# A change to a kernel

A Trainium2 kernel in Tile for eight cores. Each change is traced through the code before it is run; then its result is given, and at the end why.

## The inputs

From the reference program:

~~~python
kernel_name = 'mk_adj_resnorm_d4_adj_128_ca932c'
~~~

The reference program's inputs, by name, type and shape, before any split over the cores:

~~~text
x: bfloat16 [3327, 128]
adj: bfloat16 [3327, 3327]
L0_gnn_W: bfloat16 [128, 128]
L0_gnn_b: bfloat16 [128]
L1_gnn_Wq: bfloat16 [1024, 128]
L1_gnn_Wk: bfloat16 [1024, 128]
L1_gnn_Wv: bfloat16 [1024, 128]
L1_gnn_Wo: bfloat16 [128, 1024]
L2_gnn_W: bfloat16 [128, 128]
L2_gnn_b: bfloat16 [128]
L3_gnn_weight: bfloat16 [128, 128]
L3_gnn_att_src: bfloat16 [1, 128]
L3_gnn_att_dst: bfloat16 [1, 128]
~~~

## The kernel

This version passes the check below.

~~~python
import concourse.bass as bass
from concourse import mybir
from concourse.kernels.custom_comms.mesh import tile_mesh_allgather_device
from concourse.expressions import smin, smax
from concourse.masks import make_identity
F32 = mybir.dt.float32
BF = mybir.dt.bfloat16
AF = mybir.ActivationFunctionType
OP = mybir.AluOpType
AX = mybir.AxisListType
ET = mybir.EngineType
N = 3327
D = 128
NR = 416
PR = 104
Q = 4
T = 26
NB = 16
TOK = N * 8
GROUPS = [list(range(8))]
FLAT = 480000
SCALE = D ** -0.5
def input_shard_spec():
    return {}
def kernel(tc, ins, outs):
    nc = tc.nc
    x_d, adj_d = ins["x"], ins["adj"]
    out_d = outs[0]
    pid = nc.sync.partition_id()
    last = pid // 7
    start = nc.sync.snap(smin(pid * NR, N - NR))
    def dram(name, shape, dt=BF):
        return nc.dram_tensor(name, shape, dt)
    h0g = dram("h0g", [(8 * NR + 1) * D])
    eg = dram("eg", [8, 128, T * NR])
    flat = [dram(nm, [FLAT]) for nm in ("qf", "kf", "vf", "of")]
    yb, yg = dram("yb", [2 * D], F32), dram("yg", [9 * 2 * D], F32)
    h2g = dram("h2g", [(8 * NR + 1) * D])
    DW = D + 2
    h3g = dram("h3g", [(8 * NR + 1) * DW])
    def gather(dst, src, pattern=None, stream=None):
        tile_mesh_allgather_device(tc, dst, src, pattern, replica_groups=GROUPS, stream=stream)
    def gather_rows(g, own, width):
        dst = g[0:8 * NR * width].rearrange("(r p f) -> r p f", r=8, p=PR)
        gather(dst, own.rearrange("p q f -> p (q f)"), "R p f -> S R p f")
    from contextlib import ExitStack
    with ExitStack() as top:
        const = top.enter_context(tc.tile_pool(name="const", bufs=1))
        small = top.enter_context(tc.tile_pool(name="small", bufs=2))
        identb = const.tile([128, 128], BF, name="identb")
        make_identity(nc, identb[:])
        identf = const.tile([128, 128], F32, name="identf")
        make_identity(nc, identf[:])
        nc.scalar.preload_act_table_set("natural_log_exp_and_others")
        zrow = const.tile([1, 1024], BF, name="zrow")
        nc.vector.memset(zrow[:], 0.0)
        zrowf = const.tile([1, 256], F32, name="zrowf")
        nc.vector.memset(zrowf[:], 0.0)
        adjT = const.tile([128, T, NR + 1], BF, name="adjT")
        xT0 = const.tile([PR + 1, Q, D], F32, name="xres")
        r0 = const.tile([PR + 1, Q], F32, name="r0")
        r2 = const.tile([PR + 1, Q], F32, name="r2")
        w0T = const.tile([D, D], BF, name="w0T")
        b0 = const.tile([PR + 1, D], BF, name="b0")
        w2 = const.tile([D, D], BF, name="w2")
        b2 = const.tile([PR, D], BF, name="b2")
        w3n = const.tile([D, D], BF, name="w3n")
        w3T = const.tile([D, D], BF, name="w3T")
        att = const.tile([D, 2], BF, name="att")
        watt = const.tile([D, 2], BF, name="watt")
        watb = const.tile([D, 128], BF, name="watb")
        woT = const.tile([128, 8, D], BF, name="woT")
        def row_bcast(dst, src):
            nc.scalar.dma_start(out=dst, in_=src.rearrange("(o f) -> o f", o=1).to_broadcast([PR, D]))
        def layernorm(dst, src):
            P_ = src.shape[0]
            stats = small.tile([P_, Q, 6], F32, name="stats%d" % P_)
            mv = small.tile([P_, Q, 2], F32, name="mv%d" % P_)
            rstd = small.tile([P_, Q], F32, name="rstd%d" % P_)
            epst = small.tile([P_, Q], F32, name="epst%d" % P_)
            for q in range(Q):
                nc.vector.bn_stats(stats[:, q, :], src[:, q, :])
                nc.vector.bn_aggr(mv[:, q, :], stats[:, q, :])
            nc.vector.tensor_scalar(epst[:], mv[:, :, 1], 1e-5, None, OP.add)
            nc.scalar.activation(rstd[:], epst[:], AF.Ln)
            nc.scalar.activation(rstd[:], rstd[:], AF.Exp, scale=-0.5)
            for q in range(Q):
                nc.vector.tensor_scalar(dst[:, q, :], src[:, q, :], mv[:, q, 0:1], rstd[:, q:q + 1],
                                        OP.subtract, OP.mult)
        def load_gathered(dst, g, W=D):
            gf = g[:]
            nc.sync.dma_start(out=dst[0:112], in_=gf[0:2912 * W].rearrange("(p e) -> p e", p=112).rearrange("p (t f) -> p t f", t=T))
            nc.sync.dma_start(out=dst[112:128], in_=gf[2913 * W:3329 * W].rearrange("(p e) -> p e", p=16).rearrange("p (t f) -> p t f", t=T))
        def own_rows(flat_ap):
            return flat_ap.rearrange("(p q f) -> p q f", p=PR, q=Q)
        for g, W in ((h0g, D), (h2g, D), (h3g, DW)):
            nc.gpsimd.dma_start(out=g[8 * NR * W:(8 * NR + 1) * W].rearrange("(o f) -> o f", o=1), in_=zrow[:, 0:W])
        nc.gpsimd.dma_start(out=yg[8 * 256:9 * 256].rearrange("(o f) -> o f", o=1), in_=zrowf[:])
        for f in flat[0:3]:
            nc.gpsimd.dma_start(out=f[417 * 1024:418 * 1024].rearrange("(o f) -> o f", o=1), in_=zrow[:])
        for rr in (0, 1, 416, 417):
            nc.gpsimd.dma_start(out=flat[3][rr * 1024:(rr + 1) * 1024].rearrange("(o f) -> o f", o=1), in_=zrow[:])
        pe_ = top.enter_context(tc.tile_pool(name="ebuf", bufs=2))
        E0 = pe_.tile([128, T, NR], BF, name="E")
        NX = NR + 1
        PX = PR + 1
        RQ = [PR, PR, PR, PX]
        with tc.tile_pool(name="pa", bufs=1) as pa, tc.tile_pool(name="psa", bufs=1, space=bass.MemoryType.PSUM) as psa:
            adjn = pa.tile([PX, Q, N], BF, name="adjn")
            junk = pa.tile([PX, N], BF, name="junk")
            prev = nc.sync.snap(smax(start - 1, 0))
            asrc = adj_d[bass.ds(start, NR), :].rearrange("(p q) m -> p q m", q=Q)
            xo = pa.tile([PX, Q, D], BF, name="xo")
            nc.vector.memset(xo[:], 0.0)
            w0n = pa.tile([D, D], BF, name="w0n")
            nc.scalar.dma_start(out=w0n[:], in_=ins["L0_gnn_W"][:, :])
            nc.scalar.dma_start(out=b0[:], in_=ins["L0_gnn_b"][:].rearrange("(o f) -> o f", o=1).to_broadcast([PX, D]))
            nc.sync.dma_start(out=xo[0:PR], in_=x_d[bass.ds(start, NR), :].rearrange("(p q) f -> p q f", q=Q))
            for q in range(Q - 1):
                nc.sync.dma_start(out=adjn[0:PR, q, :], in_=asrc[:, q, :])
            nc.sync.dma_start(out=adjn[PR:PX, Q - 1, :], in_=adj_d[bass.ds(prev, 1), :])
            nc.sync.dma_start(out=adjn[0:PR, Q - 1, :], in_=asrc[:, Q - 1, :])
            nc.sync.dma_start(out=xo[PR:PX, Q - 1, :], in_=x_d[bass.ds(prev, 1), :])
            wn, wT = [], []
            for nm in ("Wk", "Wq", "Wv"):
                t_ = pa.tile([128, 8, D], BF, name="n" + nm)
                nc.sync.dma_start(out=t_[:], in_=ins["L1_gnn_" + nm][:, :].rearrange("(c p) f -> p c f", p=128))
                wn.append(t_)
                wT.append(pa.tile([D, 8, 128], BF, name="t" + nm))
            won = pa.tile([D, 1024], BF, name="won")
            nc.sync.dma_start(out=won[:], in_=ins["L1_gnn_Wo"][:, :])
            nc.sync.dma_start(out=b2[:], in_=ins["L2_gnn_b"][:].rearrange("(o f) -> o f", o=1).to_broadcast([PR, D]))
            nc.sync.dma_start(out=w2[:], in_=ins["L2_gnn_W"][:, :])
            nc.sync.dma_start(out=w3n[:], in_=ins["L3_gnn_weight"][:, :])
            nc.sync.dma_start(out=att[:, 0:1], in_=ins["L3_gnn_att_src"][0:1, :].rearrange("o f -> f o"))
            nc.sync.dma_start(out=att[:, 1:2], in_=ins["L3_gnn_att_dst"][0:1, :].rearrange("o f -> f o"))
            ms = ExitStack()
            ms.enter_context(tc.manual_schedule(engines={ET.PE, ET.Activation}))
            def bank(bufs=5):
                return psa.tile([128, 512], F32, name="big", bufs=bufs)
            def trs(dst, srcs, eng):
                k, m = srcs[0].shape[0], srcs[0].shape[1]
                pt = bank()[:].bitcast(BF)
                for i, s in enumerate(srcs):
                    nc.tensor.transpose(pt[0:m, i * 128:i * 128 + k], s, identb[0:k, 0:k])
                eng(dst, pt[0:m, 0:len(srcs) * 128].rearrange("m (n k) -> m n k", k=128)[:, :, 0:k])
            trs(w0T[:].unsqueeze(1), [w0n[:]], nc.vector.tensor_copy)
            xT = pa.tile([D, Q, PX], BF, name="xTb")
            trs(xT[:], [xo[:, q, :] for q in range(Q)], nc.vector.tensor_copy)
            rs = small.tile([PX, Q], F32, name="rs")
            nc.vector.memset(rs[:], 0.0)
            for q in range(Q):
                if q % 2 == 0:
                    nc.vector.reduce_sum(rs[0:RQ[q], q:q + 1], adjn[0:RQ[q], q, :], axis=AX.X)
                else:
                    nc.scalar.activation(junk[0:RQ[q]], adjn[0:RQ[q], q, :], AF.Copy, accum_out=rs[0:RQ[q], q:q + 1])
            nc.vector.tensor_scalar(rs[:], rs[:], 1.0, None, OP.add)
            lg = small.tile([PX, Q], F32, name="lg")
            lg2 = small.tile([PX, Q], F32, name="lg2")
            msk = small.tile([PX, Q], F32, name="msk")
            rsc = small.tile([PX, Q], F32, name="rsc")
            nc.vector.tensor_scalar(rsc[:], rs[:], 1e-18, None, OP.max)
            nc.vector.tensor_scalar(msk[:], rs[:], 0.0, None, OP.is_gt)
            nc.scalar.activation(lg[:], rsc[:], AF.Ln)
            nc.scalar.activation(r0[:], lg[:], AF.Exp, scale=-0.5)
            nc.vector.tensor_tensor(r0[:], r0[:], msk[:], OP.mult)
            nc.scalar.activation(lg2[:], rs[:], AF.Ln)
            nc.scalar.activation(r2[:], lg2[:], AF.Exp, scale=-0.5)
            h0 = pa.tile([PX, Q, D], BF, name="h0")
            ph = psa.tile([PX, Q, D], F32, name="pacc", bufs=2)
            for q in range(Q):
                nc.tensor.matmul(ph[:, q, :], xT[:, q, :], w0T[:], start=True, stop=True)
            hf = pa.tile([PX, Q, D], F32, name="hf")
            nc.vector.tensor_tensor(hf[:], ph[:], b0[:].unsqueeze(1).to_broadcast([PX, Q, D]), OP.add)
            nc.vector.tensor_tensor(h0[:], hf[:], r0[:].unsqueeze(2).to_broadcast([PX, Q, D]), OP.mult)
            gather_rows(h0g, h0[0:PR], D)
            nc.gpsimd.memset(adjT[:, T - 1, :], 0.0)
            nc.gpsimd.memset(E0[:, T - 1, :], 0.0)
            for t in range(T):
                np_ = 128 if t < T - 1 else 127
                if t % 2 == 0:
                    pt = bank()[:].bitcast(BF)
                o = (t % 2) * 512
                for q in range(Q):
                    nc.tensor.transpose(pt[0:np_, o + q * PR:o + q * PR + RQ[q]],
                                        adjn[0:RQ[q], q, t:t + 26 * (np_ - 1) + 1:26], identb[0:RQ[q], 0:RQ[q]])
                if t < T - 2 and t % 2 == 1:
                    nc.vector.tensor_copy(adjT[:, t - 1:t + 1, :], pt.rearrange("p (a e) -> p a e", a=2)[:, :, 0:NX])
                elif t >= T - 2:
                    nc.vector.tensor_copy(adjT[0:np_, t, :], pt[0:np_, o:o + NX])
            for i in range(3):
                trs(wT[i][:], [wn[i][:, c, :] for c in range(8)], nc.scalar.copy)
            trs(woT[:], [won[:, c * 128:(c + 1) * 128] for c in range(8)], nc.scalar.copy)
            trs(w3T[:].unsqueeze(1), [w3n[:]], nc.vector.tensor_copy)
            for t in range(0, T - 2, 3):
                nc.scalar.activation(E0[:, t:t + 3, :], adjT[:, t:t + 3, 0:NR], AF.Exp, scale=2.0)
            nc.scalar.activation(E0[:, T - 2, :], adjT[:, T - 2, 0:NR], AF.Exp, scale=2.0)
            nc.scalar.activation(E0[0:127, T - 1, :], adjT[0:127, T - 1, 0:NR], AF.Exp, scale=2.0)
            hg = pa.tile([128, T, D], BF, name="hg")
            load_gathered(hg, h0g)
            po = psa.tile([PX, Q, D], F32, name="pacc", bufs=2)
            for q in range(Q):
                for t in range(T):
                    nc.tensor.matmul(po[0:RQ[q], q, :], adjT[:, t, q * PR:q * PR + RQ[q]], hg[:, t, :],
                                     start=(t == 0), stop=(t == T - 1))
            y = pa.tile([PX, Q, D], F32, name="y")
            x1 = pa.tile([PX, Q, D], BF, name="x1bf")
            nc.vector.memset(y[:], 0.0)
            for q in range(Q):
                R = RQ[q]
                nc.vector.tensor_tensor(y[0:R, q], po[0:R, q], h0[0:R, q], OP.add)
                nc.vector.scalar_tensor_tensor(y[0:R, q], y[0:R, q], r0[0:R, q:q + 1], xo[0:R, q], OP.mult, OP.add)
            layernorm(xT0, y)
            nc.vector.tensor_copy(x1[:], xT0[:])
            x1T = pa.tile([D, Q, PX], BF, name="x1T")
            trs(x1T[:], [x1[:, q, :] for q in range(Q)], nc.vector.tensor_copy)
            bufs3 = []
            for i, fi in enumerate((1, 0, 2)):
                buf = pa.tile([PX, Q, 1024], BF, name="qkvbuf%d" % i)
                for q in range(Q):
                    R = RQ[q]
                    for hf_ in range(2):
                        pq = bank()
                        nc.tensor.matmul(pq[0:R], x1T[:, q, 0:R], wT[i][:, 4 * hf_:4 * hf_ + 4, :], start=True, stop=True)
                        if hf_ == 0:
                            nc.vector.tensor_copy(buf[0:R, q, 0:512], pq[0:R])
                        else:
                            nc.scalar.copy(buf[0:R, q, 512:1024], pq[0:R])
                eng = nc.sync if i < 2 else nc.scalar
                eng.dma_start(out=flat[fi][0:1024].rearrange("(o f) -> o f", o=1), in_=buf[PR:PX, Q - 1, :])
                eng.dma_start(out=flat[fi][1024:417 * 1024].rearrange("(p q f) -> p q f", p=PR, q=Q), in_=buf[0:PR])
            pw = psa.tile([128, 512], F32, name="pacc", bufs=2)
            nc.tensor.matmul(pw[:, 0:2], w3n[:], att[:], start=True, stop=True)
            nc.vector.tensor_copy(watt[:], pw[:, 0:2])
            nc.vector.tensor_copy(watb[:], pw[:, 1:2].to_broadcast([128, 128]))
            ms.close()
        off = nc.sync.snap(last * 1024 + 1024 - pid * 128)
        cc = [nc.sync.snap((pid + k) % 8) for k in range(8)]
        tok0 = [nc.sync.snap(off + smin(c * (NR * 8), (N - NR) * 8)) for c in cc]
        corr = const.tile([PR, Q, D], F32, name="corr")
        att_s = ExitStack()
        pb = att_s.enter_context(tc.tile_pool(name="pb", bufs=1, reuse_waits="tile"))
        kc = pb.tile([128, NB, 208], BF, name="kc")
        vc = pb.tile([128, NB, 208], BF, name="vc")
        qc = pb.tile([PR, 8, NB, 32], BF, name="qc")
        kp = pb.tile([128, T, 4, 32], BF, name="kp")
        qps = [pb.tile([PR, Q, 4, 32], BF, name="qp%d" % i) for i in range(4)]
        pk = att_s.enter_context(tc.tile_pool(name="kq", bufs=1, reuse_waits="tile"))
        KT = pk.tile([128, 4, T, 128], BF, name="KT")
        QT = pk.tile([128, 4, 2, NR], BF, name="QT")
        V = pk.tile([128, NB, T, 9], BF, name="V")
        O = pk.tile([PR, 8, NB, Q, 8], BF, name="O")
        pw_ = att_s.enter_context(tc.tile_pool(name="pw", bufs=4, reuse_waits="tile"))
        pss = att_s.enter_context(tc.tile_pool(name="pss", bufs=1, space=bass.MemoryType.PSUM, reuse_waits="tile"))
        def batches(f, o, b0_, nb, length):
            base = f[bass.ds(o, NB * TOK)].rearrange("(b z) -> b z", z=TOK)
            return base[b0_:b0_ + nb, 0:length]
        def load_kv(dst, f, g):
            a_ = f[bass.ds(off + 4 * g * TOK, 128 * 208)].rearrange("(p e) -> p e", p=128)
            src_ = bass.AP(a_.tensor, a_.offset, [(208, 128), (TOK, 4), (1, 208)], runtime_checks=a_.runtime_checks)
            nc.sync.dma_start(out=dst[:, 4 * g:4 * g + 4, :], in_=src_)
        def load_q(k):
            nc.sync.dma_start(out=qc[:, k], in_=batches(flat[0], tok0[k], 0, NB, NR * 8).rearrange("b (p e) -> p b e", p=PR))
        load_kv(kc, flat[1], 0)
        load_q(0)
        load_kv(vc, flat[2], 0)
        for g in range(1, 4):
            load_kv(kc, flat[1], g)
            load_kv(vc, flat[2], g)
        for k in range(1, 8):
            load_q(k)
        nc.gpsimd.memset(kp[:], 0.0)
        for qp in qps:
            nc.gpsimd.memset(qp[:], 0.0)
        nc.gpsimd.memset(V[:], 1.0)
        def pad_k(g, eng):
            eng.tensor_copy(kp[:, :, :, 0:8], kc[:, 4 * g:4 * g + 4, :].rearrange("p j (t h) -> p t j h", h=8))
        def pad_q(g, k, eng):
            eng.tensor_copy(qps[g][:, :, :, 0:8], qc[:, k, 4 * g:4 * g + 4, :].rearrange("p j (q h) -> p q j h", h=8))
        def tr_k(g, t, i, ps):
            nc.tensor.transpose(ps[:].bitcast(BF)[:, i * 128:(i + 1) * 128], kp[:, t].rearrange("p j e -> p (j e)"), identb[:])
        def ev_k(g, t0, n_, ps, eng):
            eng(KT[:, g, t0:t0 + n_, :], ps[:].bitcast(BF)[:, 0:n_ * 128].rearrange("p (n e) -> p n e", n=n_))
        def tr_q(g, k, q, ps):
            nc.tensor.transpose(ps[:].bitcast(BF)[:, q * PR:(q + 1) * PR],
                                qps[g][:, q].rearrange("p j e -> p (j e)"), identb[0:PR, 0:PR])
        def ev_q(g, k, ps, eng):
            eng(QT[:, g, k % 2, :], ps[:].bitcast(BF)[:, 0:NR])
        PIECE = 3
        LAG = 2
        S = [pss.tile([128, PIECE, 512], F32, name="S%d" % i) for i in range(2)]
        accs = [pss.tile([128, 512], F32, name="acc%d" % i) for i in range(2)]
        for a_ in accs:
            nc.vector.memset(a_[:], 0.0)
        Et = [E0] + [None] * 7
        QC = T * NR
        QB = 22
        WB = 492
        edge = [0]
        for b in range(QB):
            edge.append(edge[-1] + (WB if b < (QC - QB * (WB - 2)) // 2 else WB - 2))
        assert edge[-1] == QC
        def segments(b):
            x, end, out_ = edge[b], edge[b + 1], []
            while x < end:
                e = min(end, (x // NR + 1) * NR)
                out_.append((x // NR, x % NR, x % NR + e - x, x - edge[b]))
                x = e
            return out_
        segs = [segments(b) for b in range(QB)]
        items = [(qd, b, j) for qd in range(32) for b in range(QB) for j in range(4)]
        pieces = [items[i:i + PIECE] for i in range(0, len(items), PIECE)]
        L = len(pieces)
        hooks = {}
        def at(i, fn):
            hooks.setdefault(i, []).append(fn)
        def p0(qd):
            return 4 * QB * qd // PIECE
        def load_E(k):
            e_ = pe_.tile([128, T, NR], BF, name="E")
            nc.sync.dma_start(out=e_[:].rearrange("p t r -> p (t r)"),
                              in_=eg[bass.ds(cc[k], 1), :, :].rearrange("o p f -> (o p) f"))
            Et[k] = e_
        def qk(i):
            for u, (qd, b, j) in enumerate(pieces[i]):
                for t, n0, n1, o in segs[b]:
                    nc.tensor.matmul(S[i % 2][:, u, o:o + n1 - n0], KT[32 * j:32 * j + 8, qd % 4, t, :],
                                     QT[32 * j:32 * j + 8, qd % 4, qd // 4 % 2, n0:n1], start=True, stop=True)
        Pt = {}
        def ex(i):
            its = pieces[i]
            n_ = len(its)
            p_ = pw_.tile([128, PIECE, WB], BF, name="P")
            Pt[i] = p_
            nc.scalar.activation(p_[:, 0:n_, :], S[i % 2][:, 0:n_, 0:WB], AF.Exp, scale=SCALE)
            a = 0
            while a < n_:
                e = a
                while e < n_ and its[e][0:2] == its[a][0:2]:
                    e += 1
                qd, b, _ = its[a]
                w = edge[b + 1] - edge[b]
                er = Et[qd // 4][:].rearrange("p t n -> p (t n)")[:, edge[b]:edge[b + 1]]
                nc.vector.tensor_tensor(p_[:, a:e, 0:w], p_[:, a:e, 0:w], er.unsqueeze(1).to_broadcast([128, e - a, w]), OP.mult)
                a = e
        def fin_tr(qd, ev, q):
            nc.tensor.transpose(accs[qd % 2][:].bitcast(BF)[0:PR, q * 128:(q + 1) * 128], ev[:, q * PR:(q + 1) * PR], identb[:])
        def finish(qd):
            k, g = qd // 4, qd % 4
            fin = accs[qd % 2][:].bitcast(BF)
            f4 = fin[0:PR, 0:512].rearrange("p (q j e) -> p q j e", q=Q, e=32)
            rd = pw_.tile([PR, Q, 4, 1], F32, name="rd", bufs=2)
            nc.vector.reciprocal(rd[:], f4[:, :, :, 8:9])
            nc.vector.tensor_tensor(O[:, k, 4 * g:4 * g + 4].rearrange("p j q h -> p q j h"), f4[:, :, :, 0:8],
                                    rd[:].to_broadcast([PR, Q, 4, 8]), OP.mult)
            if k == 7:
                nc.sync.dma_start(out=batches(flat[3], tok0[k], 4 * g, 4, NR * 8).rearrange("b (p e) -> p b e", p=PR),
                                  in_=O[:, k, 4 * g:4 * g + 4].rearrange("p b q h -> p b (q h)"))
            elif g == 3:
                nc.sync.dma_start(out=batches(flat[3], tok0[k], 0, NB, NR * 8).rearrange("b (p e) -> p b e", p=PR),
                                  in_=O[:, k].rearrange("p b q h -> p b (q h)"))
        def av(i):
            p_ = Pt.pop(i)
            for u, (qd, b, j) in enumerate(pieces[i]):
                acc = accs[qd % 2]
                for t, n0, n1, o in segs[b]:
                    nc.tensor.matmul(acc[32 * j:32 * j + 9, n0:n1], V[:, 4 * (qd % 4) + j, t, :], p_[:, u, o:o + n1 - n0],
                                     start=(t == 0), stop=(t == T - 1 and n1 == NR))
                if b == QB - 1 and j == 3:
                    ev = pw_.tile([128, NR], BF, name="ev", bufs=2)
                    nc.vector.tensor_copy(ev[:], acc[:, 0:NR])
                    for q in range(Q):
                        at(i + LAG + 1 + q // 2, lambda qd=qd, ev=ev, q=q: fin_tr(qd, ev, q))
                    at(i + LAG + 2, lambda qd=qd: finish(qd))
        dve = nc.vector.tensor_copy
        for g in range(3):
            if g:
                at(p0(g), lambda g=g: pad_k(g + 1, nc.gpsimd))
                at(p0(g), lambda g=g: pad_q(g + 1, 0, nc.gpsimd))
            ps = accs[(g + 1) % 2]
            todo = [(lambda g=g, q=q, ps=ps: tr_q(g + 1, 0, q, ps)) for q in range(Q)]
            evs = {3: lambda g=g, ps=ps: ev_q(g + 1, 0, ps, dve)}
            for t0 in range(0, T, 4):
                n_ = min(4, T - t0)
                for i in range(n_):
                    todo.append(lambda g=g, t=t0 + i, i=i, ps=ps: tr_k(g + 1, t, i, ps))
                evs[len(todo) - 1] = lambda g=g, t0=t0, n_=n_, ps=ps: ev_k(g + 1, t0, n_, ps, dve)
            for n, fn in enumerate(todo):
                at(p0(g) + 6 + n * 22 // len(todo), fn)
                if n in evs:
                    at(p0(g) + 6 + n * 22 // len(todo), evs[n])
        for k in range(1, 8):
            for g in range(4):
                qd, sh = (4 * (k - 1) + g, 0) if k > 1 else (3, 4 * g)
                at(p0(qd) + 2 + sh, lambda g=g, k=k: pad_q(g, k, nc.gpsimd))
                for q in range(Q):
                    at(p0(qd) + 10 + sh + q, lambda g=g, k=k, qd=qd, q=q: tr_q(g, k, q, accs[(qd + 1) % 2]))
                at(p0(qd) + 13 + sh, lambda g=g, k=k, qd=qd: ev_q(g, k, accs[(qd + 1) % 2], dve))
        for k in range(1, 7):
            at(p0(4 * k), lambda k=k: load_E(k + 1))
        ex_ = {}
        def exch_load():
            oc = const.tile([16, 128], BF, name="oc")
            nc.sync.dma_start(out=oc[0:8], in_=flat[3][bass.ds(last * 1024, 1024)].rearrange("(c f) -> c f", c=8))
            nc.sync.dma_start(out=oc[8:16], in_=flat[3][416 * 1024:417 * 1024].rearrange("(c f) -> c f", c=8))
            ex_["oc"] = oc
        def exch_tr():
            pt = accs[0][:].bitcast(BF)
            nc.tensor.transpose(pt[:, 0:16], ex_["oc"][:], identb[0:16, 0:16])
            ocT = const.tile([128, 16], BF, name="ocT")
            nc.vector.tensor_copy(ocT[:], pt[:, 0:16])
            ex_["ocT"] = ocT
        def exch_z():
            for c in range(8):
                nc.tensor.matmul(accs[0][0:2, 128:256], ex_["ocT"][:, c::8], woT[:, c, :], start=(c == 0), stop=(c == 7))
            z = const.tile([2, D], F32, name="z")
            nc.vector.tensor_copy(z[:], accs[0][0:2, 128:256])
            nc.sync.dma_start(out=yb[:].rearrange("(o f) -> o f", o=2), in_=z[:])
            gather(yg[0:8 * 256], yb[:])
            nc.gpsimd.memset(corr[:], 0.0)
            nc.sync.dma_start(out=corr[PR - 1:PR, Q - 1, :], in_=yg[bass.ds((pid + 1) * 256, D)].rearrange("(o f) -> o f", o=1))
            nc.sync.dma_start(out=corr[0:1, 0, :], in_=yg[bass.ds((8 - last * 2) * 256 + D, D)].rearrange("(o f) -> o f", o=1))
            nc.vector.tensor_tensor(corr[:], corr[:], xT0[0:PR], OP.add)
        at(p0(29) + 6, exch_load)
        at(p0(29) + 16, exch_tr)
        at(p0(29) + 19, exch_z)
        def load_C():
            adjC = pe_.tile([128, T, NR], BF, name="E")
            nc.gpsimd.memset(adjC[:, T - 1, :], 0.0)
            acs = adj_d[:, bass.ds(start, NR)]
            nc.sync.dma_start(out=adjC[0:127], in_=acs[0:127 * T, :].rearrange("(p t) i -> p t i", t=T))
            nc.sync.dma_start(out=adjC[127:128, 0:T - 1], in_=acs[127 * T:N, :].rearrange("(o t) i -> o t i", o=1))
            ex_["adjC"] = adjC
        at(p0(28) + 5, load_C)
        pad_k(0, nc.vector)
        pad_q(0, 0, nc.gpsimd)
        for g in range(4):
            vcp = nc.gpsimd.tensor_copy(V[:, 4 * g:4 * g + 4, :, 0:8], vc[:, 4 * g:4 * g + 4, :].rearrange("p b (t h) -> p b t h", h=8))
            if g == 0:
                pad_q(1, 0, nc.gpsimd)
        with tc.manual_schedule(engines={ET.PE, ET.Activation}):
            for q in range(Q):
                tr_q(0, 0, q, accs[1])
            ev_q(0, 0, accs[1], nc.scalar.copy)
            for i in range(4):
                n_ = min(8, T - 8 * i)
                for a in range(n_):
                    tr_k(0, 8 * i + a, a, accs[i % 2])
                ev_k(0, 8 * i, n_, accs[i % 2], dve if i % 2 == 0 else nc.scalar.copy)
            pad_k(1, nc.gpsimd)
            with tc.issue_after(vcp.ins):
                gather(eg[:, :, :], E0[:].rearrange("p t r -> p (t r)"), "R p f -> S R p f", stream="e")
            load_E(1)
            qk(0)
            for i in range(L + LAG):
                if i + 1 < L:
                    qk(i + 1)
                if i < L:
                    ex(i)
                if i >= LAG:
                    av(i - LAG)
                for fn in hooks.pop(i, []):
                    fn()
            for i in sorted(hooks):
                for fn in hooks.pop(i):
                    fn()
        adjC = ex_["adjC"]
        att_s.close()
        with tc.tile_pool(name="pd", bufs=1, reuse_waits="tile") as pd, \
                tc.tile_pool(name="psd", bufs=2, space=bass.MemoryType.PSUM, reuse_waits="tile") as psa:
            def pacc():
                return psa.tile([128, 512], F32, name="pacc", bufs=3)
            def trq(dst, src, idn, dt, eng):
                pt = psa.tile([128, 8, 128], dt, name="ptr", bufs=3)
                for q in range(Q):
                    nc.tensor.transpose(pt[:, q, 0:PR], src[:, q, :], idn[0:PR, 0:PR])
                eng(dst, pt[:, 0:Q, 0:PR])
            def v4(t):
                return t[0:PR].rearrange("p (q f) -> p q f", q=Q)
            class LN:
                def __init__(self, name):
                    self.st = pd.tile([PR, Q, 6], F32, name="st" + name)
                    self.mv = pd.tile([PR, Q, 2], F32, name="mv" + name)
                    self.rs = pd.tile([PR, Q], F32, name="rs" + name)
                    self.ep = pd.tile([PR, Q], F32, name="ep" + name)
                def add(self, src, q):
                    nc.vector.bn_stats(self.st[:, q, :], src)
                    nc.vector.bn_aggr(self.mv[:, q, :], self.st[:, q, :])
                def close(self):
                    nc.vector.tensor_scalar(self.ep[:], self.mv[:, :, 1], 1e-5, None, OP.add)
                    nc.scalar.activation(self.rs[:], self.ep[:], AF.Ln)
                    nc.scalar.activation(self.rs[:], self.rs[:], AF.Exp, scale=-0.5)
                def apply(self, dst, src, q):
                    nc.vector.tensor_scalar(dst, src, self.mv[:, q, 0:1], self.rs[:, q:q + 1], OP.subtract, OP.mult)
            ones = pd.tile([128, 1], BF, name="ones")
            nc.vector.memset(ones[:], 1.0)
            onef = pd.tile([1, 1], F32, name="onef")
            nc.vector.memset(onef[:], 1.0)
            On = pd.tile([PR, Q, 1024], BF, name="On")
            nc.sync.dma_start(out=On[:], in_=flat[3][1024:417 * 1024].rearrange("(p q f) -> p q f", p=PR, q=Q))
            OT = pd.tile([128, Q, 8, PR], BF, name="OT")
            y = pd.tile([PR, Q, D], F32, name="y1")
            py = pacc()
            ln = LN("a")
            for q in range(Q):
                pt = psa.tile([128, 8, 128], BF, name="ptr", bufs=3)
                for c in range(8):
                    nc.tensor.transpose(pt[:, c, 0:PR], On[:, q, c * 128:(c + 1) * 128], identb[0:PR, 0:PR])
                (nc.vector.tensor_copy if q % 2 else nc.scalar.copy)(OT[:, q], pt[:, :, 0:PR])
            for q in range(Q):
                for c in range(8):
                    nc.tensor.matmul(v4(py)[:, q, :], OT[:, q, c, :], woT[:, c, :], start=(c == 0), stop=(c == 7))
                nc.vector.tensor_tensor(y[:, q], v4(py)[:, q], corr[:, q], OP.add)
                ln.add(y[:, q], q)
            ln.close()
            x2 = pd.tile([PR, Q, D], F32, name="x2")
            x2b = pd.tile([PR, Q, D], BF, name="x2b")
            for q in range(Q):
                ln.apply(x2b[:, q], y[:, q], q)
            for q in range(Q):
                ln.apply(x2[:, q], y[:, q], q)
            x2T = pd.tile([D, Q, PR], BF, name="x2T")
            trq(x2T[:], x2b, identb, BF, nc.vector.tensor_copy)
            ph = pacc()
            for q in range(Q):
                nc.tensor.matmul(v4(ph)[:, q, :], x2T[:, q, :], w2[:], start=True, stop=True)
            h2 = pd.tile([PR, Q, D], BF, name="h2")
            nc.vector.tensor_tensor(h2[:], v4(ph), r2[0:PR].unsqueeze(2).to_broadcast([PR, Q, D]), OP.mult)
            gather_rows(h2g, h2[:], D)
            hg = pd.tile([128, T, D], BF, name="hg2")
            load_gathered(hg, h2g)
            po = pacc()
            y2 = pd.tile([PR, Q, D], F32, name="y2")
            ln = LN("b")
            for q in range(Q):
                for t in range(T):
                    nc.tensor.matmul(v4(po)[:, q, :], adjT[:, t, q * PR:(q + 1) * PR], hg[:, t, :],
                                     start=(t == 0), stop=(t == T - 1))
                nc.vector.tensor_tensor(y2[:, q], v4(po)[:, q], h2[:, q], OP.add)
                nc.vector.scalar_tensor_tensor(y2[:, q], y2[:, q], r2[0:PR, q:q + 1], b2[:], OP.mult, OP.add)
                nc.vector.scalar_tensor_tensor(y2[:, q], y2[:, q], 0.0, x2[:, q], OP.max, OP.add)
                ln.add(y2[:, q], q)
            ln.close()
            x3 = pd.tile([PR, Q, D], F32, name="x3")
            x3b = pd.tile([PR, Q, D], BF, name="x3b")
            for q in range(Q):
                ln.apply(x3b[:, q], y2[:, q], q)
            x3T = pd.tile([D, Q, PR], BF, name="x3T")
            trq(x3T[:], x3b, identb, BF, nc.vector.tensor_copy)
            ph, pas = pacc(), pacc()
            for q in range(Q):
                nc.tensor.matmul(v4(ph)[:, q, :], x3T[:, q, :], w3T[:], start=True, stop=True)
                nc.tensor.matmul(pas[0:PR, q:q + 1], x3T[:, q, :], watt[:, 0:1], start=True, stop=True)
            H = pd.tile([PR, Q, DW], BF, name="H")
            nc.scalar.copy(H[:, :, 0:D], v4(ph))
            nc.vector.tensor_copy(H[:, :, D], pas[0:PR, 0:Q])
            nc.vector.tensor_tensor(H[:, :, D + 1], pas[0:PR, 0:Q], H[:, :, D], OP.subtract)
            gather_rows(h3g, H[:], DW)
            for q in range(Q):
                ln.apply(x3[:, q], y2[:, q], q)
            pad_ = pacc()
            nc.tensor.matmul(pad_[:, 0:NR], watb[:], x3T[:].rearrange("d q p -> d p q"), start=True, stop=True)
            Hg = pd.tile([128, T, DW], BF, name="Hg")
            load_gathered(Hg, h3g, DW)
            asf = pd.tile([128, T], F32, name="asf")
            nc.vector.tensor_tensor(asf[:], Hg[:, :, D], Hg[:, :, D + 1], OP.add)
            as2 = pd.tile([128, T], F32, name="as2")
            nc.vector.tensor_scalar(as2[:], asf[:], 0.2, None, OP.mult)
            pZ = psa.tile([128, 512], F32, name="pZ", bufs=1)
            pD = psa.tile([1, 512], F32, name="pD", bufs=1)
            for t0 in range(0, T, 2):
                e1 = pd.tile([128, 2, NR], BF, name="e1", bufs=3)
                e2 = pd.tile([128, 2, NR], BF, name="e2", bufs=3)
                t1 = pd.tile([128, 2, NR], BF, name="t1", bufs=3)
                t2 = pd.tile([128, 2, NR], BF, name="t2", bufs=3)
                for i in range(2):
                    nc.scalar.activation(e1[:, i], pad_[:, 0:NR], AF.Exp, bias=asf[:, t0 + i:t0 + i + 1], scale=1.0)
                    nc.scalar.activation(e2[:, i], pad_[:, 0:NR], AF.Exp, bias=as2[:, t0 + i:t0 + i + 1], scale=0.2)
                nc.vector.tensor_tensor(e1[:], e1[:], e2[:], OP.max)
                nc.vector.tensor_tensor(t1[:], e1[:], adjC[:, t0:t0 + 2, :], OP.mult)
                nc.vector.tensor_tensor(t2[:], t1[:], adjC[:, t0:t0 + 2, :], OP.mult)
                for i in range(2):
                    t = t0 + i
                    nc.tensor.matmul(pD[:, 0:NR], ones[:], t1[:, i], start=(t == 0), stop=(t == T - 1))
                    nc.tensor.matmul(pZ[:, 0:NR], Hg[:, t, 0:D], t2[:, i], start=(t == 0), stop=(t == T - 1))
            zT = pd.tile([128, NR], F32, name="zT")
            dT = pd.tile([1, NR], F32, name="dT")
            nc.scalar.copy(dT[:], pD[:, 0:NR])
            nc.vector.tensor_copy(zT[:], pZ[:, 0:NR])
            pd4 = pacc()
            for q in range(Q):
                nc.tensor.matmul(pd4[0:PR, q:q + 1], dT[:, q::Q], onef[:], start=True, stop=True)
            rd4 = pd.tile([PR, Q], F32, name="rd4")
            nc.vector.reciprocal(rd4[:], pd4[0:PR, 0:Q])
            y3 = pd.tile([PR, Q, D], F32, name="y3")
            pz4 = pacc()
            ln = LN("c")
            for q in range(Q):
                nc.tensor.transpose(v4(pz4)[:, q, :], zT[:, q::Q], identf[:])
                nc.vector.scalar_tensor_tensor(y3[:, q], v4(pz4)[:, q], rd4[:, q:q + 1], x3[:, q], OP.mult, OP.add)
                ln.add(y3[:, q], q)
            ln.close()
            x4 = pd.tile([PR, Q, D], BF, name="x4")
            for q in range(Q):
                ln.apply(x4[:, q], y3[:, q], q)
            ev8 = pd.tile([PR, 8, Q * D], BF, name="ev8")
            gather(ev8[:], x4[:].rearrange("p q f -> p (q f)"), "R p f -> S p R f")
            o3 = out_d[0:7 * NR, :].rearrange("(r p q) f -> p r (q f)", r=7, p=PR)
            nc.sync.dma_start(out=o3[:, 0:4], in_=ev8[:, 0:4])
            nc.scalar.dma_start(out=o3[:, 4:7], in_=ev8[:, 4:7])
            nc.sync.dma_start(out=out_d[N - NR + 4:N, :].rearrange("(p q) f -> p (q f)", q=Q), in_=ev8[1:PR, 7])
            nc.scalar.dma_start(out=out_d[N - NR + 1:N - NR + 4, :].rearrange("(o q) f -> o (q f)", o=1), in_=ev8[0:1, 7, D:])
~~~

## The check

Each version is built for the chip and then run in the instruction-level simulator with its race detector on. The run must end, and the outputs must be finite and agree with the reference within bounds. A version can fail by a data race, a semaphore race, a deadlock, NaN or inf, wrong values, a read of memory that it has not written, or a refusal by the build. The simulator fills memory that was never written with NaN and refuses most reads of bytes that still belong to an earlier tile. Tile gives a tile its slot at its first write; tiles of one tag take their slots in the order in which the code first writes them, while other ready work may be reordered; a deadlock over slots is found when the kernel is built.

## Change 1, to the kernel above

~~~diff
--- before.py
+++ after.py
@@ -28,12 +28,16 @@
     out_d = outs[0]
     pid = nc.sync.partition_id()
     last = pid // 7
+    pida = nc.scalar.partition_id()
+    starta = nc.scalar.snap(smin(pida * NR, N - NR))
     start = nc.sync.snap(smin(pid * NR, N - NR))
     def dram(name, shape, dt=BF):
         return nc.dram_tensor(name, shape, dt)
     h0g = dram("h0g", [(8 * NR + 1) * D])
     eg = dram("eg", [8, 128, T * NR])
     flat = [dram(nm, [FLAT]) for nm in ("qf", "kf", "vf", "of")]
+    HEAD = 129
+    head = [dram(nm, [HEAD * 1024]) for nm in ("qh", "kh", "vh")]
     yb, yg = dram("yb", [2 * D], F32), dram("yg", [9 * 2 * D], F32)
     h2g = dram("h2g", [(8 * NR + 1) * D])
     DW = D + 2
@@ -72,7 +76,7 @@
         woT = const.tile([128, 8, D], BF, name="woT")
         def row_bcast(dst, src):
             nc.scalar.dma_start(out=dst, in_=src.rearrange("(o f) -> o f", o=1).to_broadcast([PR, D]))
-        def layernorm(dst, src):
+        def layernorm(dst, src, keep=None):
             P_ = src.shape[0]
             stats = small.tile([P_, Q, 6], F32, name="stats%d" % P_)
             mv = small.tile([P_, Q, 2], F32, name="mv%d" % P_)
@@ -87,6 +91,10 @@
             for q in range(Q):
                 nc.vector.tensor_scalar(dst[:, q, :], src[:, q, :], mv[:, q, 0:1], rstd[:, q:q + 1],
                                         OP.subtract, OP.mult)
+            if keep is not None:
+                kept.append(lambda: [nc.vector.tensor_scalar(keep[:, q, :], src[:, q, :], mv[:, q, 0:1], rstd[:, q:q + 1],
+                                                             OP.subtract, OP.mult) for q in range(Q)])
+        kept = []
         def load_gathered(dst, g, W=D):
             gf = g[:]
             nc.sync.dma_start(out=dst[0:112], in_=gf[0:2912 * W].rearrange("(p e) -> p e", p=112).rearrange("p (t f) -> p t f", t=T))
@@ -113,14 +121,15 @@
             xo = pa.tile([PX, Q, D], BF, name="xo")
             nc.vector.memset(xo[:], 0.0)
             w0n = pa.tile([D, D], BF, name="w0n")
-            nc.scalar.dma_start(out=w0n[:], in_=ins["L0_gnn_W"][:, :])
-            nc.scalar.dma_start(out=b0[:], in_=ins["L0_gnn_b"][:].rearrange("(o f) -> o f", o=1).to_broadcast([PX, D]))
-            nc.sync.dma_start(out=xo[0:PR], in_=x_d[bass.ds(start, NR), :].rearrange("(p q) f -> p q f", q=Q))
-            for q in range(Q - 1):
-                nc.sync.dma_start(out=adjn[0:PR, q, :], in_=asrc[:, q, :])
+            nc.sync.dma_start(out=adjn[0:PR, 0, :], in_=asrc[:, 0, :])
+            nc.scalar.dma_start(out=xo[0:PR], in_=x_d[bass.ds(starta, NR), :].rearrange("(p q) f -> p q f", q=Q))
+            nc.sync.dma_start(out=adjn[0:PR, 1, :], in_=asrc[:, 1, :])
+            nc.sync.dma_start(out=adjn[0:PR, 2, :], in_=asrc[:, 2, :])
             nc.sync.dma_start(out=adjn[PR:PX, Q - 1, :], in_=adj_d[bass.ds(prev, 1), :])
             nc.sync.dma_start(out=adjn[0:PR, Q - 1, :], in_=asrc[:, Q - 1, :])
             nc.sync.dma_start(out=xo[PR:PX, Q - 1, :], in_=x_d[bass.ds(prev, 1), :])
+            nc.sync.dma_start(out=w0n[:], in_=ins["L0_gnn_W"][:, :])
+            nc.sync.dma_start(out=b0[:], in_=ins["L0_gnn_b"][:].rearrange("(o f) -> o f", o=1).to_broadcast([PX, D]))
             wn, wT = [], []
             for nm in ("Wk", "Wq", "Wv"):
                 t_ = pa.tile([128, 8, D], BF, name="n" + nm)
@@ -149,11 +158,19 @@
             trs(xT[:], [xo[:, q, :] for q in range(Q)], nc.vector.tensor_copy)
             rs = small.tile([PX, Q], F32, name="rs")
             nc.vector.memset(rs[:], 0.0)
-            for q in range(Q):
-                if q % 2 == 0:
-                    nc.vector.reduce_sum(rs[0:RQ[q], q:q + 1], adjn[0:RQ[q], q, :], axis=AX.X)
-                else:
-                    nc.scalar.activation(junk[0:RQ[q]], adjn[0:RQ[q], q, :], AF.Copy, accum_out=rs[0:RQ[q], q:q + 1])
+            rh = small.tile([PX, Q], F32, name="rh")
+            nc.vector.memset(rh[:], 0.0)
+            def rsum_v(q, dst, a, e):
+                nc.vector.reduce_sum(dst[0:RQ[q], q:q + 1], adjn[0:RQ[q], q, a:e], axis=AX.X)
+            def rsum_a(q, dst, a, e):
+                nc.scalar.activation(junk[0:RQ[q], a:e], adjn[0:RQ[q], q, a:e], AF.Copy, accum_out=dst[0:RQ[q], q:q + 1])
+            HN = 1600
+            rsum_v(0, rs, 0, N)
+            rsum_a(1, rs, 0, N)
+            for q in (2, 3):
+                rsum_v(q, rs, 0, HN)
+                rsum_a(q, rh, HN, N)
+            nc.vector.tensor_tensor(rs[:], rs[:], rh[:], OP.add)
             nc.vector.tensor_scalar(rs[:], rs[:], 1.0, None, OP.add)
             lg = small.tile([PX, Q], F32, name="lg")
             lg2 = small.tile([PX, Q], F32, name="lg2")
@@ -210,8 +227,7 @@
                 R = RQ[q]
                 nc.vector.tensor_tensor(y[0:R, q], po[0:R, q], h0[0:R, q], OP.add)
                 nc.vector.scalar_tensor_tensor(y[0:R, q], y[0:R, q], r0[0:R, q:q + 1], xo[0:R, q], OP.mult, OP.add)
-            layernorm(xT0, y)
-            nc.vector.tensor_copy(x1[:], xT0[:])
+            layernorm(x1, y, keep=xT0)
             x1T = pa.tile([D, Q, PX], BF, name="x1T")
             trs(x1T[:], [x1[:, q, :] for q in range(Q)], nc.vector.tensor_copy)
             bufs3 = []
@@ -226,9 +242,13 @@
                             nc.vector.tensor_copy(buf[0:R, q, 0:512], pq[0:R])
                         else:
                             nc.scalar.copy(buf[0:R, q, 512:1024], pq[0:R])
-                eng = nc.sync if i < 2 else nc.scalar
-                eng.dma_start(out=flat[fi][0:1024].rearrange("(o f) -> o f", o=1), in_=buf[PR:PX, Q - 1, :])
-                eng.dma_start(out=flat[fi][1024:417 * 1024].rearrange("(p q f) -> p q f", p=PR, q=Q), in_=buf[0:PR])
+                nc.sync.dma_start(out=head[fi][0:1024].rearrange("(o f) -> o f", o=1), in_=buf[PR:PX, Q - 1, :])
+                nc.sync.dma_start(out=head[fi][1024:HEAD * 1024].rearrange("(p q f) -> p q f", p=32, q=Q), in_=buf[0:32])
+                bufs3.append((fi, buf))
+            for fi, buf in bufs3:
+                nc.scalar.dma_start(out=flat[fi][0:1024].rearrange("(o f) -> o f", o=1), in_=buf[PR:PX, Q - 1, :])
+                nc.scalar.dma_start(out=flat[fi][1024:417 * 1024].rearrange("(p q f) -> p q f", p=PR, q=Q), in_=buf[0:PR])
+            kept.pop()()
             pw = psa.tile([128, 512], F32, name="pacc", bufs=2)
             nc.tensor.matmul(pw[:, 0:2], w3n[:], att[:], start=True, stop=True)
             nc.vector.tensor_copy(watt[:], pw[:, 0:2])
@@ -255,15 +275,17 @@
         def batches(f, o, b0_, nb, length):
             base = f[bass.ds(o, NB * TOK)].rearrange("(b z) -> b z", z=TOK)
             return base[b0_:b0_ + nb, 0:length]
+        def quad0(f, o, parts, n):
+            a_ = f[bass.ds(o, parts * n)].rearrange("(p e) -> p e", p=parts)
+            return bass.AP(a_.tensor, a_.offset, [(n, parts), (TOK, 4), (1, n)], runtime_checks=a_.runtime_checks)
         def load_kv(dst, f, g):
-            a_ = f[bass.ds(off + 4 * g * TOK, 128 * 208)].rearrange("(p e) -> p e", p=128)
-            src_ = bass.AP(a_.tensor, a_.offset, [(208, 128), (TOK, 4), (1, 208)], runtime_checks=a_.runtime_checks)
-            nc.sync.dma_start(out=dst[:, 4 * g:4 * g + 4, :], in_=src_)
+            nc.sync.dma_start(out=dst[:, 4 * g:4 * g + 4, :], in_=quad0(f, off + 4 * g * TOK, 128, 208))
         def load_q(k):
             nc.sync.dma_start(out=qc[:, k], in_=batches(flat[0], tok0[k], 0, NB, NR * 8).rearrange("b (p e) -> p b e", p=PR))
-        load_kv(kc, flat[1], 0)
-        load_q(0)
-        load_kv(vc, flat[2], 0)
+        load_kv(kc, head[1], 0)
+        nc.sync.dma_start(out=qc[:, 0, 0:4], in_=quad0(head[0], tok0[0], PR, 32))
+        load_kv(vc, head[2], 0)
+        nc.sync.dma_start(out=qc[:, 0, 4:NB], in_=batches(flat[0], tok0[0], 4, NB - 4, NR * 8).rearrange("b (p e) -> p b e", p=PR))
         for g in range(1, 4):
             load_kv(kc, flat[1], g)
             load_kv(vc, flat[2], g)
@@ -278,9 +300,9 @@
         def pad_q(g, k, eng):
             eng.tensor_copy(qps[g][:, :, :, 0:8], qc[:, k, 4 * g:4 * g + 4, :].rearrange("p j (q h) -> p q j h", h=8))
         def tr_k(g, t, i, ps):
-            nc.tensor.transpose(ps[:].bitcast(BF)[:, i * 128:(i + 1) * 128], kp[:, t].rearrange("p j e -> p (j e)"), identb[:])
+            nc.tensor.transpose(ps[:, i * 128:(i + 1) * 128], kp[:, t].rearrange("p j e -> p (j e)"), identb[:])
         def ev_k(g, t0, n_, ps, eng):
-            eng(KT[:, g, t0:t0 + n_, :], ps[:].bitcast(BF)[:, 0:n_ * 128].rearrange("p (n e) -> p n e", n=n_))
+            eng(KT[:, g, t0:t0 + n_, :], ps[:, 0:n_ * 128].rearrange("p (n e) -> p n e", n=n_))
         def tr_q(g, k, q, ps):
             nc.tensor.transpose(ps[:].bitcast(BF)[:, q * PR:(q + 1) * PR],
                                 qps[g][:, q].rearrange("p j e -> p (j e)"), identb[0:PR, 0:PR])
@@ -373,6 +395,10 @@
                         at(i + LAG + 1 + q // 2, lambda qd=qd, ev=ev, q=q: fin_tr(qd, ev, q))
                     at(i + LAG + 2, lambda qd=qd: finish(qd))
         dve = nc.vector.tensor_copy
+        def half(t0):
+            return 512 - t0 // 4 % 2 * 512
+        def bfv(ps):
+            return ps[:].bitcast(BF)
         for g in range(3):
             if g:
                 at(p0(g), lambda g=g: pad_k(g + 1, nc.gpsimd))
@@ -383,8 +409,8 @@
             for t0 in range(0, T, 4):
                 n_ = min(4, T - t0)
                 for i in range(n_):
-                    todo.append(lambda g=g, t=t0 + i, i=i, ps=ps: tr_k(g + 1, t, i, ps))
-                evs[len(todo) - 1] = lambda g=g, t0=t0, n_=n_, ps=ps: ev_k(g + 1, t0, n_, ps, dve)
+                    todo.append(lambda g=g, t=t0 + i, i=i, ps=ps, o=half(t0): tr_k(g + 1, t, i, bfv(ps)[:, o:o + 512]))
+                evs[len(todo) - 1] = lambda g=g, t0=t0, n_=n_, ps=ps, o=half(t0): ev_k(g + 1, t0, n_, bfv(ps)[:, o:o + 512], dve)
             for n, fn in enumerate(todo):
                 at(p0(g) + 6 + n * 22 // len(todo), fn)
                 if n in evs:
@@ -399,6 +425,20 @@
         for k in range(1, 7):
             at(p0(4 * k), lambda k=k: load_E(k + 1))
         ex_ = {}
+        PE_ = 64
+        On = const.tile([PR, Q, 1024], BF, name="On")
+        OT = const.tile([128, Q, 8, PR], BF, name="OT")
+        orows = flat[3][1024:417 * 1024].rearrange("(p q f) -> p q f", p=PR, q=Q)
+        def early_load():
+            nc.sync.dma_start(out=On[0:PE_], in_=orows[0:PE_])
+        def early_tr(q, c):
+            nc.tensor.transpose(accs[0][:].bitcast(BF)[:, q % 2 * 512 + c * 64:q % 2 * 512 + c * 64 + PE_],
+                                On[0:PE_, q, c * 128:(c + 1) * 128], identb[0:PE_, 0:PE_])
+            if c == 7:
+                dve(OT[:, q, :, 0:PE_], accs[0][:].bitcast(BF)[:, q % 2 * 512:q % 2 * 512 + 512].rearrange("p (c e) -> p c e", c=8))
+        at(p0(31) + 8, early_load)
+        for n in range(32):
+            at(p0(31) + 14 + n * 14 // 32, lambda n=n: early_tr(n // 8, n % 8))
         def exch_load():
             oc = const.tile([16, 128], BF, name="oc")
             nc.sync.dma_start(out=oc[0:8], in_=flat[3][bass.ds(last * 1024, 1024)].rearrange("(c f) -> c f", c=8))
@@ -433,7 +473,7 @@
             ex_["adjC"] = adjC
         at(p0(28) + 5, load_C)
         pad_k(0, nc.vector)
-        pad_q(0, 0, nc.gpsimd)
+        pad_q(0, 0, nc.vector)
         for g in range(4):
             vcp = nc.gpsimd.tensor_copy(V[:, 4 * g:4 * g + 4, :, 0:8], vc[:, 4 * g:4 * g + 4, :].rearrange("p b (t h) -> p b t h", h=8))
             if g == 0:
@@ -445,8 +485,8 @@
             for i in range(4):
                 n_ = min(8, T - 8 * i)
                 for a in range(n_):
-                    tr_k(0, 8 * i + a, a, accs[i % 2])
-                ev_k(0, 8 * i, n_, accs[i % 2], dve if i % 2 == 0 else nc.scalar.copy)
+                    tr_k(0, 8 * i + a, a, accs[i % 2][:].bitcast(BF))
+                ev_k(0, 8 * i, n_, accs[i % 2][:].bitcast(BF), dve if i % 2 == 0 else nc.scalar.copy)
             pad_k(1, nc.gpsimd)
             with tc.issue_after(vcp.ins):
                 gather(eg[:, :, :], E0[:].rearrange("p t r -> p (t r)"), "R p f -> S R p f", stream="e")
@@ -496,17 +536,15 @@
             nc.vector.memset(ones[:], 1.0)
             onef = pd.tile([1, 1], F32, name="onef")
             nc.vector.memset(onef[:], 1.0)
-            On = pd.tile([PR, Q, 1024], BF, name="On")
-            nc.sync.dma_start(out=On[:], in_=flat[3][1024:417 * 1024].rearrange("(p q f) -> p q f", p=PR, q=Q))
-            OT = pd.tile([128, Q, 8, PR], BF, name="OT")
+            nc.sync.dma_start(out=On[PE_:PR], in_=orows[PE_:PR])
             y = pd.tile([PR, Q, D], F32, name="y1")
             py = pacc()
             ln = LN("a")
             for q in range(Q):
                 pt = psa.tile([128, 8, 128], BF, name="ptr", bufs=3)
                 for c in range(8):
-                    nc.tensor.transpose(pt[:, c, 0:PR], On[:, q, c * 128:(c + 1) * 128], identb[0:PR, 0:PR])
-                (nc.vector.tensor_copy if q % 2 else nc.scalar.copy)(OT[:, q], pt[:, :, 0:PR])
+                    nc.tensor.transpose(pt[:, c, 0:PR - PE_], On[PE_:PR, q, c * 128:(c + 1) * 128], identb[PE_:PR, PE_:PR])
+                (nc.vector.tensor_copy if q % 2 else nc.scalar.copy)(OT[:, q, :, PE_:PR], pt[:, :, 0:PR - PE_])
             for q in range(Q):
                 for c in range(8):
                     nc.tensor.matmul(v4(py)[:, q, :], OT[:, q, c, :], woT[:, c, :], start=(c == 0), stop=(c == 7))
@@ -517,8 +555,6 @@
             x2b = pd.tile([PR, Q, D], BF, name="x2b")
             for q in range(Q):
                 ln.apply(x2b[:, q], y[:, q], q)
-            for q in range(Q):
-                ln.apply(x2[:, q], y[:, q], q)
             x2T = pd.tile([D, Q, PR], BF, name="x2T")
             trq(x2T[:], x2b, identb, BF, nc.vector.tensor_copy)
             ph = pacc()
@@ -527,6 +563,8 @@
             h2 = pd.tile([PR, Q, D], BF, name="h2")
             nc.vector.tensor_tensor(h2[:], v4(ph), r2[0:PR].unsqueeze(2).to_broadcast([PR, Q, D]), OP.mult)
             gather_rows(h2g, h2[:], D)
+            for q in range(Q):
+                ln.apply(x2[:, q], y[:, q], q)
             hg = pd.tile([128, T, D], BF, name="hg2")
             load_gathered(hg, h2g)
             po = pacc()
~~~

### Trace

1. Hunks in order.
 - `pida`, `starta` on the scalar engine; three DRAM tensors `head`, 129*1024 elements each.
 - `layernorm` gains `keep`, deferred through `kept`.
 - The first loads are reordered; `xo[0:PR]` moves to the scalar queue, `w0n` and `b0` to sync.
 - Row sums are split at `HN = 1600`, with a new `rh` tile.
 - `layernorm(x1, y, keep=xT0)` replaces the cast.
 - q/k/v are stored to `head` by sync, then to `flat` by scalar.
 - `quad0`; the first k, q and v loads read `head`.
 - `tr_k` and `ev_k` take a bf16 view; hooks alternate halves of an `accs` bank.
 - `On` and `OT` move to `const`; `early_load` and `early_tr` handle partitions 0:64.
 - `pad_q(0, 0)` moves to vector; the tail handles partitions 64:104; the `x2` apply moves below the h2 gather.

2. First loads. `starta` is the same `smin(pid * NR, N - NR)`, held by the engine that issues the DMA, so the register and queue match. `xo` is zeroed by vector before both DMAs into it, and Tile orders those overlapping writes. `asrc` rows 0 to 3 and the `prev` row are each still loaded once. `w0n` and `b0` are loaded before their readers in the code.

3. Row sums. Are all columns counted once? q=0: vector 0:3327. q=1: ACT 0:3327. q=2,3: vector 0:1600 into `rs`, ACT 1600:3327 into `rh`. `rh` is zeroed, so its columns 0 and 1 add nothing. Row 104 exists only for q=3 (`RQ[3]` = 105); for q<3 it stays 0, then 1 after the `+ 1.0`. Accumulation is into F32. The sum is the same apart from rounding order.

4. Deferred layernorm. `x1` is written directly in bf16 from the same expression. The lambda reads `y`, `mv` and `rstd`; there is only one `layernorm` call, so those tags do not rotate, and `kept.pop()()` runs while `pa` is open. `xT0` is first read in `exch_z`, much later in the code. Every row 0:105 of `xT0` is written, as before.

5. Who writes `head` before its reads? `fi` runs 1, 0, 2 for Wk, Wq, Wv; names qh, kh, vh match. Row 0 comes from `buf[PR:PX, Q-1]`; `[1024:129*1024]` is 131072 = 32*4*1024 elements from `buf[0:32]`. So all 132096 elements are written with the content of flat rows 0 to 128. K read: `off` = last*1024+1024-pid*128: pid 0 gives 1024, pid 3 gives 640, pid 7 gives 1152. The furthest element is 1152 + 3*26616 + 26624 = 107624, inside 132096. Q read: pid 7 has tok0[0] = 1152 + 23288 = 24440; end 24440 + 79848 + 3328 = 107616. Even an interval bound of `off` = 2048 gives about 108520. No unwritten element is read.

6. `quad0` shape for q: [(32,104),(26616,4),(1,32)] into `qc[:, 0, 0:4]`, shape [104,4,32]; element tok0 + b*TOK + p*32 + e equals the old "b (p e) -> p b e". The rest, `qc[:, 0, 4:NB]`, is 12 batches from `flat[0]`. The k and v patterns are unchanged. `load_kv` for g=1..3 still reads `flat`, now written by the scalar queue; Tile orders DRAM reads after those DMAs by semaphore, which is the ordering the Trainium skill's DMA page asks for.

7. Do the scalar stores stall the ordered ACT stream for ever? They come after all three buffers' copies, and for their data wait only for earlier DVE and ACT copies. The attention tiles that reuse the stored buffers' bytes wait until those stores finish; nothing earlier needs those tiles. No cycle.

8. Halves of the `accs` bank. `half(0)`=512, `half(4)`=0, `half(24)`=512. `tr_q` fills bf16 columns 0:416, so t0=0 goes to 512:1024, t0=4 returns to 0:512 after `ev_q` has been issued. The last, t0=24, has n_=2, columns 512:768. Could PE write one half while DVE reads the other, a collision in one bank? Tile serializes same-bank pairs of two engines within a tensor, and both halves are views of one tile. The prologue passes the full 1024-column bf16 view with up to 8*128 columns; it fits. Hooks run p0(g)+6 to p0(g)+27, between `finish(g-1)` and the first `av` of g+1.

9. `early_load` at p0(31)+8. p0(31) = 2728//3 = 909, so 917. It reads rows 1 to 256, elements 1024 to 263168. qd 31 writes batches 12..15, from at least off + 319392: not needed. qd 30 writes batches 8..11: its last item 2727 is in piece 909, so `finish(30)` is hooked at 913, traced before 917. Earlier `k<7` groups were stored at g==3. On pid 7 elements 1024:1152 precede `off` = 1152; row 1 was zeroed by gpsimd and the correction covers it as before. The DRAM write-to-read is a tracked dependency.

10. `early_tr` at 923 to 936 writes `accs[0]`; qd 31 accumulates in `accs[1]`, and `accs[0]` was last read by `finish(30)` at 913. Columns q%2*512 + c*64 + 64 reach 1024. The bits a bf16 transpose clears matter to no open group, since that bank holds none. c==7 copies 512 columns to `OT[:, q, :, 0:64]`. PE waits for `On`, whose load waits on `finish(30)` and earlier stores: no cycle. L = 939, so all `early_tr` hooks fire.

11. Tail. `On[64:104]` is 40 rows starting at partition 64, with `identb[64:104, 64:104]`, an identity at the same start partition: the skill's TensorE page allows operand starts at 0/32/64/96. Output `pt[:, c, 0:40]` has an even count from a word boundary, so the PSUM transpose pairing holds. `OT` columns 64:104 complete the 104. All `pt` transposes use one row tile.

12. Space. `const` grows by 8192 + 6656 = 14848, to about 49.3 KB; `ebuf` 43264; `small` under 1 KB. With `pa` about 88 KB the total is near 181 KB; with attention pools (32256 + 48960 + 13696) near 188 KB, against about 213 KB. PSUM counts are unchanged.

13. `x2` apply: `ln` is still `LN("a")` there, as `LN("b")` is built later, and `x2` is read only in the y2 loop. `pad_q(0, 0, nc.vector)` writes `qps[0]` after the gpsimd memset, a tracked overlap.

14. Weighing: no fault has been found. The riskiest access is `early_load` reading `flat[3]` before qd 31 is stored; the batch offset 12*26616 = 319392 beyond 263168, with `finish(30)` at 913, closes it. Next is the half-bank sharing, closed by same-bank serialization. The forecast is a pass.

Verdict before the run: it passes the check (chance of passing: 85 in 100).

### Result

The version passed the check.

## Why change 1 passed

A near version produced NaN or inf:

~~~text
concourse.bass_interp.WorkerFailure: Worker process crashed during simulation: 2 (exit code 1), 3 (exit code 1), 4 (exit code 1), 5 (exit code 1), 6 (exit code 1), 7 (exit code 1)
Worker 2 raised bass_rust.NonfiniteError: qf has 128 nan elements, 0.2403846153846154%
(The other workers' errors are in this exception's `raised`, and on stderr.)
~~~

From that version to this one:

~~~diff
--- before.py
+++ after.py
@@ -247,4 +247,5 @@
                 bufs3.append((fi, buf))
             for fi, buf in bufs3:
+                nc.scalar.dma_start(out=flat[fi][0:1024].rearrange("(o f) -> o f", o=1), in_=buf[PR:PX, Q - 1, :])
                 nc.scalar.dma_start(out=flat[fi][1024:417 * 1024].rearrange("(p q f) -> p q f", p=PR, q=Q), in_=buf[0:PR])
             kept.pop()()
~~~

The place most easily broken is row 0 of `flat[0]`. The first k, q and v loads now read `head`, which makes a row-0 copy in `flat` look spare. It is not spare for q.

`load_q(k)` for k = 1..7 still reads `flat[0]` at `tok0[k]` = `off + smin(c * (NR * 8), (N - NR) * 8)`. Where c = (pid + k) % 8 is 0, that is `off`, starting with batch 0. For pids 1 to 6 `off` is 896 down to 256, inside row 0. Pid 0 has 1024 and pid 7 has 1152, beyond it. The k and v groups left in `flat` start at `off` + 4*26616 or later, so only `qf` is exposed.

The line that keeps it right is `nc.scalar.dma_start(out=flat[fi][0:1024]...)` in the `bufs3` loop. The near version lacks exactly that line, so its row 0 stayed unwritten and the simulator's NaN fill was read. The message fits: 128 of 16*3328 = 53248 elements is 0.24038%, and 128 = 1024 - 896, pid 1's share. Worker 2 is then likely pid 1 in a count from 1, and workers 2 to 7 pids 1 to 6.

The deciding rule here, that every element these loads read from `flat` must first be written under that name, comes from the check; the NaN fill and the message show it.

On a chip. No chip run of this version is shown, and a pass in the simulator leaves that open.

The trace in hindsight. The forecast was right, but the trace did not reach the risk the near version exposes. Step 5 decided it for `head`, whose reads end at 107624 of 132096. For `flat`, step 6 followed only `qc[:, 0, 4:NB]` and `load_kv` for g=1..3, and step 7 only whether the stores could stall the ACT stream. The seven other `load_q(k)` calls, one of which starts in row 0 on pids 1 to 6, were never traced to their writer. The pass settles, for the simulator, the half-bank sharing of step 8, the early `flat[3]` read of step 9 and the space of step 12.

To carry over. When some reads of a buffer move to a smaller copy, list every read left on the old buffer, per core and per loop index, and check that each element's store still stands under the old name.
